# A change to a kernel

A Trainium2 kernel in raw Bass. Each change is traced through the code before it is run; then its result is given, and at the end why.

## The inputs

From the reference program:

~~~python
kernel_name = 'mk_hybrid_d1_jaxref_r8_807b40'
~~~

The reference program's inputs, by name, type and shape:

~~~text
L0_attn_a_x: float32 [2, 2048, 128]
L0_attn_a_w_qkv: float32 [128, 3072]
L0_attn_a_w_conv: float32 [16, 1, 13, 1]
L0_attn_a_w_fc: float32 [1024, 128]
L0_attn_a_b_fc: float32 [128]
L0_attn_b_W_attn: float32 [128, 384]
L0_attn_b_b_attn: float32 [384]
L0_attn_b_W_proj: float32 [128, 128]
L0_attn_b_b_proj: float32 [128]
L0_ffn_w_gate: float32 [352, 128]
L0_ffn_w_up: float32 [352, 128]
L0_ffn_w_down: float32 [128, 352]
~~~

## The kernel

This version passes the check below. Parts that the changes do not touch are left out, as marked.

~~~python
from contextlib import ExitStack
import concourse.bass as bass
from concourse import mybir
F32 = mybir.dt.float32
BF16 = mybir.dt.bfloat16
ALU = mybir.AluOpType
ACT = mybir.ActivationFunctionType
AX = mybir.AxisListType.X
P = 128
B, N = 2, 2048
NT = N // P
TILES = B * NT
# ... lines 13 to 17 left out
WO = 114
WI = WO + 2 * HALO
NW = 3
GRP = NW * WO
NG = -(-N // GRP)
NPAD = NG * GRP + 2 * HALO
HG = 4
U = HG * B
CH = H * DH // P
ITERS = 6
WN = NW * NG
LEAD = 2 * ITERS
F = 352
NWT = 6 * P + F
FK = (P, P, F - 2 * P)
BLK = 16
PN = TILES // 2
QN = TILES // 4
FILL = 4
HB, D = 16, 8
QD = 4
QW = QD * P
RG = 4
HR = HB // RG
VW = D + HR * D
RND = 4194304.0
RND_MIN = RND * (1.0 + 2.0 ** -7)
GATE_BANK, X_BANK, T_BANK, OUT_BANK = 0, 7, 5, 5
# ... lines 46 to 52 stand in the diff
          wg_d, wu_d, wd_d, eye_d, scaled_eye_d, tri_d, blockmask_d, headones_d, rowhead_d, valid_d, centre_d, out_d):
    with ExitStack() as ctx:
        def sb(name, shape, dt=F32):
            return ctx.enter_context(nc.sbuf_tensor(name, shape, dt))
        class Signals(dict):
            def __missing__(self, name):
                self[name] = ctx.enter_context(nc.semaphore(name))
                return self[name]
        s = Signals()
        def need(eng, name, value):
            if not (isinstance(value, int) and value <= 0):
                eng.wait_ge(s[name], value)
        X = sb("X", [P, TILES, P])
        eye_store = sb("eye", [P, P + 2])
        eye = eye_store[:, 0:P]
        stats = sb("stats", [P, TILES, 6])
        mv = sb("mv", [P, TILES, 2])
        ln = sb("ln", [P, 4, TILES])
        lnc = sb("lnc", [P, 5])
        one = lnc[:, 4:5]
        rstd, shift = ln[:, 1, :], ln[:, 3, :]
        arena = sb("arena", [P, HG * B * NG * GRP])
        used = [0]
        def part(n):
            used[0] += n
            return arena[:, used[0] - n:used[0]]
        AT = arena[:, :].rearrange("p (g n) -> p g n", g=HG)
        a_bd, aT_bd, wqkvT = (arena[:, k:k + n].rearrange("p (u c) -> p u c", c=P) for k, n in
# ... lines 81 to 147 left out
        xb = part(QW).rearrange("p (k c) -> p k c", c=P)
        xbT, eq, ek, qk = (part(QW) for _ in range(4))
# ... lines 150 to 155 left out
        state, ynT = ([part(P) for _ in range(2)] for _ in range(2))
        qbd = [t[:, :].rearrange("p (h t) -> p h t", t=QW) for t in (wqkv, qbd1)]
        vbd = [t[:, 0:QD * HB * VW].rearrange("p (k n) -> p k n", k=QD) for t in (early0, early1)]
        ps = ctx.enter_context(nc.psum_tensor("ps", [P, 8, 512], F32))
        psf = ps[:, :, :].rearrange("p a b -> p (a b)")
        def banks(k, n, width):
            return psf[:, k * 512:(k + n) * 512].rearrange("p (u n) -> p u n", n=width)
        def quad_banks(q):
            return banks(2 * (q % 2), 2, 2 * P)
        def pair_bank(g):
            return 4 + g % 4
        def unit(n):
            b, g = divmod(n, HG)
            return b, g, B * g + b
        def of_batch(t, b):
            return t.rearrange("p (g b) c -> p g b c", b=B)[:, :, b, :]
        def score_bank(w):
            return 2 if w < LEAD else 7
        def conv_bank(w):
            return 3 if w < LEAD - 2 else 4 + w % 2
        def ffn_tiles(p, n):
            return p * TILES + n
        def ffn_pairs(p, n):
            return p * PN + n
        def ffn_quads(p, n):
            return p * QN + n
        def x_bank(q):
# ... lines 183 to 188 stand in the diff
        @block.sync
        def _(sp):
            xv = x_d.rearrange("b (t p) c -> p (b t) c", p=P)
            def load_x(q):
                sp.dma_start(X[:, q * QD:(q + 1) * QD, :], xv[:, q * QD:(q + 1) * QD, :]).then_inc(s[f"x_loaded{q}"], 16)
            def load_qk(half):
                for k in range(2):
                    c = k * CH + half * CH // 2
                    sp.dma_start(wqkvT[:, c:c + CH // 2, :],
                                 wqkvT_d[c * P:(c + CH // 2) * P, :].rearrange("(c p) n -> p c n", p=P)).then_inc(s[f"qk_loaded{half}"], 16)
            load_x(0)
            sp.dma_start(eye_store[:, :], eye_d).then_inc(s["eye_loaded"], 16)
            load_x(1)
            load_x(2)
            load_qk(0)
            load_x(3)
            load_x(4)
            load_qk(1)
            for q in range(5, QN):
                load_x(q)
            sp.wait_ge(s["wn_zeroed"], 1)
            for j, w in enumerate((wg_d, wu_d)):
                sp.dma_start(wn[:, 3 * j * P:(3 * j + 2) * P].rearrange("p (c n) -> p c n", n=P),
                             w[0:2 * P, :].rearrange("(c p) n -> p c n", p=P)).then_inc(s["ffn_loaded"], 16)
                sp.dma_start(wn[0:FK[2], (3 * j + 2) * P:(3 * j + 3) * P], w[2 * P:F, :]).then_inc(s["ffn_loaded"], 16)
            sp.dma_start(wn[:, 6 * P:NWT], wd_d).then_inc(s["ffn_loaded"], 16)
            sp.dma_start(band[:, :, :], band_d).then_inc(s["band_loaded"], 16)
# ... lines 216 to 236 left out
        def _(g):
# ... lines 238 to 240 left out
            def ffn(p):
# ... lines 242 to 259 left out
                def step(r):
# ... lines 261 to 263 left out
                    if 0 <= r - 1 < PN:
# ... lines 265 to 324 left out
            def lin_cap(q, t, ready, done):
                g.wait_ge(s[ready], q + 1)
                nc.gpsimd.tensor_scalar(out=t, in0=t, scalar1=1.0, scalar2=0.0, op0=ALU.min, op1=ALU.max).then_inc(s[done], 1)
            def lin_qk(q):
                g.wait_ge(s["lin_kcum_done"], q + 1)
                need(g, "lin_den_done", q)
                tt(out=qk, in0=phq[q % 2], in1=kcum[q % 2], op=ALU.mult).then_inc(s["lin_qk_done"], 1)
            def lin_select(n):
                g.wait_ge(s["lin_raw_copied"], n + 1)
                need(g, "lin_num_done", n - 1)
                nc.gpsimd.affine_select(out=masked[n % 2][:, 8:16, :], in_=raw.rearrange("p (h t) -> p h t", t=P),
                                        pattern=[[0, 8], [1, P]], compare_op=ALU.is_ge, fill=0.0, base=0,
                                        channel_multiplier=-1).then_inc(s["lin_masked_pool"], 1)
            for n in range(TILES):
                if n % QD == 0 and n > 0:
                    layernorm_moments(1, n // QD - 1)
                if n in ATT_FILL:
                    step0(ATT_FILL[n])
            layernorm_moments(1, QN - 1)
            g.wait_ge(s["b_loaded"], 16 * 8)
            for r in range(PN + 3):
                step0(r)
                if r == 16:
                    lin_qk(0)
                finish0(r)
                if r == 15:
                    lin_cap(0, eq, "lin_eq_done", "lin_eq_capped")
# ... lines 352 to 358 stand in the diff
                q, phase = (n + 1) // QD + 1, (n + 1) % QD
# ... lines 360 to 371 stand in the diff
                if n in LIN_FILL:
                    step1(LIN_FILL[n])
            layernorm_moments(3, QN - 1)
            for r in range(PN + 3):
                step1(r)
        @block.scalar
        def _(a):
            act = nc.scalar.activation
            def held(name, value):
                a.wait_ge(s[name], value)
                a.nop(nofuse=True)
            def normalise_tiles(q):
                a.wait_ge(s["moment_step"], (q + 1) * QD)
                for t in range(q * QD, q * QD + 3):
                    last = act(XN[:, t, :], X[:, t, :], ACT.Identity, scale=rstd[:, t:t + 1], bias=shift[:, t:t + 1])
                last.then_inc(s["xn_act"], 1)
            def xnT_copy(q):
                b, t = divmod(q * QD, NT)
                a.wait_ge(s["xnT_done"], q + 1)
                act(xl[:, b, t // 2 * 4:t // 2 * 4 + 2 * QD].rearrange("p (t k) -> p t k", k=2), quad_banks(q)[:, :, P:P + 2],
                    ACT.Copy).then_inc(s["xl_copied"], 1)
                act(XNT[:, b, HALO + t * P:HALO + (t + QD) * P].rearrange("p (k c) -> p k c", c=P), quad_banks(q)[:, :, 0:P],
                    ACT.Copy).then_inc(s["xnT_copied"], 1)
            def product_copy(t, g):
                a.wait_ge(s["pairs_done"], g + 1)
                act(t[:, g % 4 * 4:g % 4 * 4 + 4, :], banks(pair_bank(g), 1, P), ACT.Copy).then_inc(s["pairs_copied_act"], 1)
            def g_copy(t, k, bank):
                a.wait_ge(s["g_done"], k + 1)
                act(t[:, :, k % 2 * HM // 2:(k % 2 + 1) * HM // 2].rearrange("p b (h m) -> p b h m", m=M),
                    ps[:, bank, :].rearrange("p (h b m) -> p b h m", b=B, m=M), ACT.Copy,
# ... lines 402 to 418 left out
            act(aT_bd[:, 0:4, :], banks(0, 1, P), ACT.Copy).then_inc(s["aT_copied"], 1)
            a.wait_ge(s["aT_summed"], 1)
            act(aT_bd[:, 4:8, :], banks(1, 1, P), ACT.Copy).then_inc(s["aT_copied"], 1)
            def weights_copy():
                a.wait_ge(s["wT_done"], 1)
                act(wguT[:, :].rearrange("p (g n) -> p g n", g=2), ps[:, 5:7, 0:F], ACT.Copy)
                act(wdT[:, 0:2, :], ps[:, 7, 0:2 * P].rearrange("p (c n) -> p c n", n=P), ACT.Copy)
                act(wdT[0:FK[2], 2, :], ps[0:FK[2], 7, 2 * P:3 * P], ACT.Copy).then_inc(s["wT_copied"], 1)
            weights_copy()
            def mh_copy(k):
                a.wait_ge(s["mh_done"], k + 1)
                act(Mh[:, CH * k:CH * (k + 1), :], banks(3 * k + 3, 2, P), ACT.Copy).then_inc(s["mh_copied"], 1)
            def newton_y(i, hf):
# ... lines 432 to 434 left out
                act(y[:, 4 * hf:4 * hf + 4, :], banks(hf, 1, P), ACT.Copy, scale=0.25 if i else small[:, 2:3]).then_inc(s["y_copied"], 1)
# ... lines 436 to 438 left out
            def att1_copy(w):
                a.wait_ge(s["conv_done"], w + 1)
                act(AT[:, :, w * WO:(w + 1) * WO], ps[:, conv_bank(w), 0:HG * WO].rearrange("p (g n) -> p g n", g=HG),
                    ACT.Copy).then_inc(s["conv_copied"], 1)
# ... lines 443 to 462 left out
            def att3_copies(n):
                for k in (1, 3):
                    a.wait_ge(s["p3T_done"], 4 * n + k + 1)
                    act(P3T[:, 4 * k:4 * k + 4, :], banks(5, 1, P), ACT.Copy).then_inc(s["p3T_copied_act"], 1)
            def att3_value(n):
                a.wait_ge(s["av_done"], n + 1)
                a.wait_ge(s["s3_recip"], n + 1)
                act(y3[:, unit(n)[2], :], ps[:, 6, 0:P], ACT.Copy, scale=m3[:, 2, n % B:n % B + 1]).then_inc(s["y3_done"], 1)
            def w3_copy(b, k):
                a.wait_ge(s["w3_done"], 3 * b + k + 1)
                act(of_batch((y3T, Fv, W3)[k], b), banks(W3_BANKS[b][k], 1, P), ACT.Copy).then_inc(s["w3_copied"], 1)
# ... lines 474 to 498 left out
            def ffn(p):
# ... lines 500 to 508 left out
                def xT_copy(q):
                    n = ffn_quads(p, q)
                    a.wait_ge(s["fx_T"], n + 1)
                    need(a, "f_up", ffn_tiles(p, (q - 1) * QD))
                    act(xT[q % 2], ps[:, x_bank(q), :].rearrange("p (k c) -> p k c", k=QD), ACT.Copy).then_inc(s["fx_T_copied"], 1)
# ... lines 514 to 518 left out
                def hT_copy(r):
                    n = ffn_pairs(p, r)
                    need(a, "f_down", n - 1)
                    for k in range(2):
                        a.wait_ge(s["fh_T"], 2 * n + k + 1)
                        act(hT[r % 2][:, k, :, :], ps[:, T_BANK + k, 0:3 * P].rearrange("p (c n) -> p c n", c=3),
                            ACT.Copy).then_inc(s["fh_T_copied"], 1)
                def down_copy(r):
                    n = ffn_pairs(p, r)
                    a.wait_ge(s["f_down"], n + 1)
                    act(X[:, 2 * r:2 * r + 2, :], ps[:, T_BANK + 1, 0:2 * P].rearrange("p (k c) -> p k c", k=2), ACT.Copy).then_inc(s["f_x_done"], 1)
                def offset_x(q):
                    n = ffn_quads(p, q)
                    a.wait_ge(s["fx_ratio"], n + 1)
                    need(a, "fx_grid", n)
                    act(xoff[:, :], ps[:, X_BANK, :], ACT.Square, scale=SQ).then_inc(s["fx_offset"], 1)
                    a.wait_ge(s["fx_offset"], 2 * n + 1)
                    act(xoff[:, :], xoff[:, :], ACT.Identity, bias=lnc[:, 3:4]).then_inc(s["fx_offset"], 1)
                def offset_h(r):
                    n = ffn_pairs(p, r)
                    a.wait_ge(s["fh_ratio"], n + 1)
                    need(a, "fh_grid", n - 1)
                    act(hoff[r % 2][:, :].rearrange("p (k n) -> p k n", k=2), up_banks(r), ACT.Square, scale=SQ).then_inc(s["fh_offset"], 1)
                    a.wait_ge(s["fh_offset"], 2 * n + 1)
                    act(hoff[r % 2][:, :], hoff[r % 2][:, :], ACT.Identity, bias=lnc[:, 3:4]).then_inc(s["fh_offset"], 1)
                def step(r):
                    q = (r + FILL) // 2
                    if 0 <= r + 1 < PN:
                        silu(2 * r + 2)
                    if 0 <= r - 2 < PN:
                        hT_copy(r - 2)
                    if 0 <= r + 1 < PN:
                        silu(2 * r + 3)
                    if r % 2 == 0 and 0 < q <= QN:
                        xT_copy(q - 1)
                    if r % 2 == 0 and q < QN:
                        offset_x(q)
                    if r % 2 and q + 1 < QN:
# ... lines 557 to 562 stand in the diff
            (step0, normalise0), (step1, normalise1) = ffn(0), ffn(1)
            def lin_norm(q):
                a.wait_ge(s["moment_step"], 2 * TILES + (q + 1) * QD)
                need(a, "lin_xT_done", q)
                for k in range(QD):
                    t = q * QD + k
                    last = act(xb[:, k, :], X[:, t, :], ACT.Identity, scale=rstd[:, t:t + 1], bias=shift[:, t:t + 1])
                last.then_inc(s["lin_xb_done"], 1)
# ... lines 571 to 581 stand in the diff
            def lin_pk(q):
                a.wait_ge(s["lin_pkT_done"], q + 1)
                need(a, "lin_state_added", lin_states((q - 1) * QD))
                act(pk[q % 2], ps[:, FRONT_A, :].rearrange("p (k c) -> p k c", c=P), ACT.Copy).then_inc(s["lin_pk_copied"], 1)
            def lin_spread(q):
                a.wait_ge(s["lin_rden_done"], q + 1)
                need(a, "lin_rdenT_done", q)
                act(rdenB.rearrange("p (k h i) -> p k h i", k=QD, i=D), rden.unsqueeze(3).broadcast_to([P, QD, HB, D]),
                    ACT.Copy).then_inc(s["lin_rden_spread"], 1)
            def lin_raw(n):
                a.wait_ge(s["lin_s23_done"], n + 1)
                need(a, "lin_masked_pool", n)
                act(raw.rearrange("p (a n) -> p a n", a=2), ps[:, SCORE_BANK + 2:SCORE_BANK + 4, :], ACT.Copy).then_inc(s["lin_raw_copied"], 1)
            def lin_yT(n):
                a.wait_ge(s["lin_num_done"], n + 1)
                need(a, "lin_proj_done", n - 1)
                act(ynT[n % 2], ps[:, NUM_BANK, 0:P], ACT.Copy).then_inc(s["lin_yT_copied"], 1)
            normalise0(0)
            for r in ATT_FILL.values():
                step0(r)
            a.wait_ge(s["b_loaded"], 16 * 8)
            for r in range(PN + 3):
                step0(r)
                if r == 11:
                    lin_norm(0)
# ... lines 607 to 637 stand in the diff
                    step1(LIN_FILL[n])
            for r in range(PN + 3):
                step1(r)
        @block.vector
        def _(v):
            tt, ts, stt = nc.vector.tensor_tensor, nc.vector.tensor_scalar, nc.vector.scalar_tensor_tensor
            reduce, copy, recip = nc.vector.tensor_reduce, nc.vector.tensor_copy, nc.vector.reciprocal
            def tile_stats(p, t):
                nc.vector.bn_stats(out=stats[:, t, :], in_=X[:, t, :]).then_inc(s["stats_raw"], 1)
                v.wait_ge(s["stats_raw"], p * TILES + t + 1)
                nc.vector.bn_aggr(out=mv[:, t, :], in_=stats[:, t, :]).then_inc(s["stats_done"], 1)
            def normalise_tile(q):
                v.wait_ge(s["moment_step"], (q + 1) * QD)
                t = q * QD + 3
                ts(out=XN[:, t, :], in0=X[:, t, :], scalar1=rstd[:, t:t + 1], scalar2=shift[:, t:t + 1],
                   op0=ALU.mult, op1=ALU.add).then_inc(s["xn_dve"], 1)
            def product_copy(t, g):
                v.wait_ge(s["pairs_done"], g + 1)
                copy(out=t[:, g % 4 * 4:g % 4 * 4 + 4, :], in_=banks(pair_bank(g), 1, P)).then_inc(s["pairs_copied_dve"], 1)
            for q in range(QN):
                v.wait_ge(s[f"x_loaded{q}"], 16)
                for t in range(q * QD, (q + 1) * QD):
                    tile_stats(0, t)
                if q > 0:
                    normalise_tile(q - 1)
            product_copy(kqM, 0)
            product_copy(kqM, 1)
            normalise_tile(QN - 1)
# ... lines 666 to 796 left out
            def ffn(p):
# ... lines 798 to 834 left out
                    v.wait_ge(s["f_up"], ffn_tiles(p, 2 * r + 2))
# ... lines 836 to 852 left out
                def step(r):
                    q = (r + FILL) // 2
                    x_new, x_old = r % 2 == 0 and q < QN, r % 2 == 1 and q < QN
                    if 0 <= r < PN:
# ... lines 857 to 861 left out
                    if 0 <= r < PN:
# ... lines 863 to 865 left out
                    if 0 <= r - 1 < PN:
                        move_h(r - 1)
                    if 0 <= r < PN:
# ... lines 869 to 871 left out
                    if 0 <= r < PN:
# ... lines 873 to 875 left out
                    if p == 0 and 0 <= r - 3 < PN:
# ... lines 877 to 879 left out
                    if 0 <= r < PN:
# ... lines 881 to 883 left out
            def lin_phi(q):
                v.wait_ge(s["lin_eq_capped"], q + 1)
                need(v, "lin_qk_done", q - 1)
                stt(out=phq[q % 2], in0=ps[:, FRONT_B, :], scalar=bias_qk[:, 2:3], in1=eq, op0=ALU.add,
                    op1=ALU.max).then_inc(s["lin_phq_done"], 1)
                v.wait_ge(s["lin_ek_capped"], q + 1)
                need(v, "lin_s23_done", (q - 1) * QD)
                stt(out=phk[q % 2], in0=ps[:, FRONT_A, :], scalar=bias_qk[:, 3:4], in1=ek, op0=ALU.add,
                    op1=ALU.max).then_inc(s["lin_phk_done"], 1)
            def lin_scan(q):
                v.wait_ge(s["lin_phk_done"], q + 1)
                need(v, "lin_qk_done", q - 1)
                fresh = q % (NT // QD) == 0
                if not fresh:
                    v.wait_ge(s["lin_kcum_done"], q)
                nc.vector.tensor_tensor_scan(out=kcum[q % 2], data0=one[:, 0:1].broadcast_to([P, QW]), data1=phk[q % 2],
                                             initial=0.0 if fresh else kcum[1 - q % 2][:, QW - 1:QW], op0=ALU.mult,
                                             op1=ALU.add).then_inc(s["lin_kcum_done"], 1)
            def lin_v(q):
                v.wait_ge(s["lin_v_done"], q + 1)
                need(v, "lin_num_done", (q - 1) * QD)
                need(v, "lin_state_added", lin_states((q - 1) * QD))
                tt(out=vbd[q % 2].rearrange("p k (h w) -> p k h w", w=VW)[:, :, :, 0:D],
                   in0=ps[:, FRONT_B, :].rearrange("p (k h j) -> p k h j", k=QD, j=D),
                   in1=bias_v[:, :].rearrange("p (h j) -> p h j", j=D).unsqueeze(1).broadcast_to([P, QD, HB, D]),
                   op=ALU.add).then_inc(s["lin_v_copied"], 1)
            def lin_den(q):
                v.wait_ge(s["lin_den_done"], q + 1)
                ts(out=den, in0=ps[:, FRONT_B, 0:QD * HB].rearrange("p (k h) -> p k h", h=HB), scalar1=1e-6, scalar2=None,
                   op0=ALU.add).then_inc(s["lin_den_copied"], 1)
# ... lines 914 to 923 stand in the diff
                last.then_inc(s["lin_qbd_done"], 1)
            def lin_mask(n):
                v.wait_ge(s["lin_s01_done"], n + 1)
                need(v, "lin_num_done", n - 1)
                tt(out=masked[n % 2][:, 0:8, :], in0=psf[:, SCORE_BANK * QW:(SCORE_BANK + 2) * QW].rearrange("p (h t) -> p h t", t=P),
                   in1=tri[:, :].unsqueeze(1).broadcast_to([P, 8, P]), op=ALU.mult).then_inc(s["lin_masked_dve"], 1)
            def lin_state(n):
                v.wait_ge(s["lin_state_added"], lin_states(n + 1))
                need(v, "lin_num_done", n)
                tt(out=state[(n + 1) % 2], in0=ps[:, STATE_BANK, 0:P], in1=blockmask[:, :], op=ALU.mult).then_inc(s["lin_state_copied"], 1)
            def lin_out(n):
                v.wait_ge(s["lin_proj_done"], n + 1)
                v.wait_ge(s["lin_bias_added"], n // QD + 1)
                tt(out=X[:, n, :], in0=ps[:, NUM_BANK, 0:P], in1=X[:, n, :], op=ALU.add).then_inc(s["lin_x_done"], 1)
            def lin_stats(n):
                v.wait_ge(s["lin_x_done"], n + 1)
                tile_stats(3, n)
            for n in range(TILES):
                v.wait_ge(s["bfc_added"], n // QD + 1)
                att_out(n)
                if n > 0:
                    v.wait_ge(s["att_x_done"], n)
                    tile_stats(1, n - 1)
                if n in ATT_FILL:
                    step0(ATT_FILL[n])
# ... lines 949 to 954 stand in the diff
                    v.wait_ge(s["vbd_zeroed"], 2)
                    ts(out=bias_qk[:, 2:4], in0=bias_qk[:, 0:2], scalar1=1.0, scalar2=None, op0=ALU.add).then_inc(s["lin_bias_qk"], 1)
                if r == 15:
                    v.wait_ge(s["lin_bias_qk"], 1)
                    lin_phi(0)
                if r == 16:
                    lin_scan(0)
# ... lines 962 to 989 stand in the diff
            lin_stats(TILES - 1)
            for r in range(PN + 3):
                step1(r)
        @block.tensor
        def _(pe):
            mm, tp = nc.tensor.matmul, nc.tensor.transpose
            pe.wait_ge(s["eye_loaded"], 16)
            def quad_transposes(q):
                need(pe, "xnT_copied", q - 1)
                need(pe, "xl_copied", q - 1)
                pe.wait_ge(s["xn_act"], q + 1)
                for k in range(QD):
                    if k == 3:
                        pe.wait_ge(s["xn_dve"], q + 1)
                    last = mm(quad_banks(q)[:, k, 0:P + 2], XN[:, q * QD + k, :], eye_store[:, :], start=True, stop=True)
                last.then_inc(s["xnT_done"], 1)
            def pair_products(k, half):
                need(pe, "pairs_copied_dve", 2 * half + 2 if k else 0)
                for c in range(4):
                    for r in range(2):
                        ch, rows = 4 * half + c, slice(DH * r, DH * r + DH)
                        last = mm(banks(pair_bank(2 * half + r), 1, P)[:, c, :], wqkvT[rows, (1 - k) * CH + ch, :],
                                  wqkvT[rows, k * CH + ch, :], start=True, stop=True)
                        if c == 3:
                            last.then_inc(s["pairs_done"], 1)
            def landmark_products(t, bank, half):
                for k in range(8):
# ... lines 1017 to 1046 left out
            for u in range(U):
                last = tp(banks(0, 2, P)[:, u, :], a_bd[:, u, :], eye[:, :])
            last.then_inc(s["aT_done"], 1)
            pe.wait_ge(s["w_quant"], 1)
            for g in range(2):
                for c in range(3):
                    tp(ps[:, 5 + g, c * P:c * P + FK[c]], wq[0:FK[c], (3 * g + c) * P:(3 * g + c + 1) * P],
                       eye[0:FK[c], 0:FK[c]])
            for c in range(3):
                last = tp(ps[0:FK[c], 7, c * P:(c + 1) * P], wq[:, 6 * P + c * P:6 * P + c * P + FK[c]], eye[:, :])
            last.then_inc(s["wT_done"], 1)
            pe.wait_ge(s["sums_done"], 1)
            for k in range(2):
                last = mm(ps[0:1, 2, k * P:(k + 1) * P], small[:, k:k + 1], eye[:, :], start=True, stop=True)
# ... lines 1061 to 1132 left out
            def att3_transposes(n):
                pe.wait_ge(s["s3_exp"], n + 1)
                for k in range(4):
                    need(pe, "p3T_copied_act" if k % 2 else "p3T_copied_dve", 2 * n + k // 2)
                    for t in range(4):
                        last = tp(banks(4 + k % 2, 1, P)[:, t, :], P3[:, (4 * k + t) * P:(4 * k + t + 1) * P], eye[:, :])
# ... lines 1139 to 1147 left out
            def w3_turn(b):
                pe.wait_ge(s["y3_done"], HG * (b + 1))
                need(pe, "w3_copied", 3 * b)
                for g in range(HG):
                    last = tp(banks(W3_BANKS[b][0], 1, P)[:, g, :], y3[:, B * g + b, :], eye[:, :])
# ... lines 1153 to 1201 left out
            def ffn(p):
                def x_transposes(q, r):
                    n = ffn_quads(p, q)
                    pe.wait_ge(s["fx_quant"], n + 1)
                    need(pe, "fh_T_copied", 2 * ffn_pairs(p, min(max(r - 1, 0), PN)))
                    for k in range(QD):
                        last = tp(ps[:, x_bank(q), k * P:(k + 1) * P], xquant[:, k, :], eye[:, :])
# ... lines 1209 to 1218 left out
                def h_transposes(r):
# ... lines 1220 to 1223 left out
                    for k in range(2):
                        if k == 1:
                            need(pe, "f_x_done", n)
                        for c in range(3):
                            last = tp(ps[0:FK[c], T_BANK + k, c * P:(c + 1) * P], hquant[r % 2][:, k, c * P:c * P + FK[c]], eye[:, :])
                        last.then_inc(s["fh_T"], 1)
                def down_mms(r):
                    n = ffn_pairs(p, r)
                    pe.wait_ge(s["fh_T_copied"], 2 * n + 2)
                    for k in range(2):
                        for c in range(3):
                            last = mm(ps[:, T_BANK + 1, k * P:(k + 1) * P], hT[r % 2][0:FK[c], k, c, :], wdT[0:FK[c], c, :],
                                      start=(c == 0), stop=False)
                        last = mm(ps[:, T_BANK + 1, k * P:(k + 1) * P], eye[:, :], X[:, 2 * r + k, :], start=False, stop=True)
                    last.then_inc(s["f_down"], 1)
                def step(r):
                    q = (r + FILL) // 2
                    if 0 <= r + 1 < PN:
                        gate(2 * r + 3)
                    if r % 2 == 0 and 0 < q <= QN:
                        x_transposes(q - 1, r)
                    if 0 <= r + 1 < PN:
                        up(2 * r + 2)
                        up(2 * r + 3)
                    if 0 <= r - 2 < PN:
                        down_mms(r - 2)
                    if 0 <= r + 2 < PN:
                        gate(2 * r + 4)
                    if 0 <= r - 1 < PN:
                        h_transposes(r - 1)
                return step
# ... lines 1255 to 1268 stand in the diff
                for k in range(QD):
                    last = mm(ps[:, FRONT_B, k * P:(k + 1) * P], xbT[:, k * P:(k + 1) * P], wattn[:, 2 * P:3 * P], start=True, stop=True)
                last.then_inc(s["lin_v_done"], 1)
                pe.wait_ge(s["lin_phk_done"], q + 1)
                for k in range(QD):
                    last = tp(ps[:, FRONT_A, k * P:(k + 1) * P], phk[q % 2][:, k * P:(k + 1) * P], eye[:, :])
                last.then_inc(s["lin_pkT_done"], 1)
            def lin_den_mms(q):
                pe.wait_ge(s["lin_qk_done"], q + 1)
                pe.wait_ge(s["lin_v_copied"], q + 1)
                for k in range(QD):
                    last = mm(ps[:, FRONT_B, k * HB:(k + 1) * HB], qk[:, k * P:(k + 1) * P], headones[:, :], start=True, stop=True)
                last.then_inc(s["lin_den_done"], 1)
            def lin_rdenT(q):
                pe.wait_ge(s["lin_rden_spread"], q + 1)
                pe.wait_ge(s["lin_pk_copied"], q + 1)
                for k in range(QD):
                    last = tp(ps[:, FRONT_A, k * P:(k + 1) * P], rdenB[:, k * P:(k + 1) * P], eye[:, :])
                last.then_inc(s["lin_rdenT_done"], 1)
            def lin_scores(n):
                q, k = divmod(n, QD)
                pe.wait_ge(s["lin_qbd_done"], q + 1)
                need(pe, "lin_masked_dve", n)
                for r in range(RG):
                    if r == 2:
                        need(pe, "lin_raw_copied", n)
                    last = mm(ps[:, SCORE_BANK + r, :].rearrange("p (h t) -> p h t", t=P), phk[q % 2][32 * r:32 * r + 32, k * P:(k + 1) * P],
# ... lines 1296 to 1299 left out
            def lin_attend(n):
# ... lines 1301 to 1307 left out
                pe.wait_ge(s["lin_masked_dve"], n + 1)
                pe.wait_ge(s["lin_masked_pool"], n + 1)
                for j in range(HR):
                    for r in range(RG):
                        w = r * HR * VW + 32 * j
                        last = mm(ps[32 * r:32 * r + 32, NUM_BANK, 0:P], vbd[q % 2][:, k, w:w + 32], masked[n % 2][:, r * HR + j, :],
                                  start=fresh and j == 0, stop=j == HR - 1, skip_group_check=True)
                last.then_inc(s["lin_num_done"], 1)
            def lin_state_mm(n):
                q, k = divmod(n, QD)
                pe.wait_ge(s["lin_pk_copied"], q + 1)
                need(pe, "lin_state_copied", lin_states(n))
                mm(ps[:, STATE_BANK, 0:P], pk[q % 2][:, k, :], vbd[q % 2][:, k, :].rearrange("p (h w) -> p h w", w=VW)[:, :, 0:D],
                   start=n % NT == 0, stop=True, skip_group_check=True).then_inc(s["lin_state_added"], 1)
            def lin_proj(n):
                pe.wait_ge(s["lin_yT_copied"], n + 1)
                mm(ps[:, NUM_BANK, 0:P], ynT[n % 2], wproj[:, :], start=True, stop=True).then_inc(s["lin_proj_done"], 1)
            for n in range(TILES):
                if n == 2:
                    w3_fold(1)
                if n == 4:
                    w3_last(1)
                if n % NT == 0:
                    pe.wait_ge(s["w3_copied"], 3 * (n // NT + 1))
                att_out(n)
                if n in ATT_FILL:
                    step0(ATT_FILL[n])
            pe.wait_ge(s["b_loaded"], 16 * 8)
# ... lines 1336 to 1356 stand in the diff
                front = q < TILES // QD
# ... lines 1358 to 1376 stand in the diff
                if r == 1:
                    pe.wait_ge(s["lin_x_done"], TILES)
                step1(r)
_OUT = (B, N, P)
def kernel(**inputs):
    import numpy as np
    import concourse.bacc as bacc
    from concourse.bass_utils import run_bass_kernel_spmd
    w = {k: np.ascontiguousarray(a) for k, a in inputs.items()}
    qkv = w["L0_attn_a_w_qkv"]
    taps = w["L0_attn_a_w_conv"].reshape(H, KW)
    band = np.zeros((WI, H, WO), taps.dtype)
    for t in range(KW):
        for m in range(WO):
            band[m + t, :, m] = taps[:, t]
    eye = np.eye(P, dtype=np.float32)
    token = np.arange(NG * NW)[None, :] * WO - HALO + np.arange(WI)[:, None]
    blockmask = np.kron(np.eye(HB), np.ones((D, D)))
    headones = np.kron(np.eye(HB), np.ones((D, 1)))
    rowhead = np.tile(np.kron(np.eye(HR), np.ones((D, 1))), (RG, 1))
    arrays = {
        "x": w["L0_attn_a_x"], "wqkvT": np.ascontiguousarray(qkv.T), "band": band,
        "wfc": w["L0_attn_a_w_fc"], "bfc": w["L0_attn_a_b_fc"], "wattn": w["L0_attn_b_W_attn"],
        "battn": w["L0_attn_b_b_attn"], "wproj": w["L0_attn_b_W_proj"], "bproj": w["L0_attn_b_b_proj"],
        "wg": w["L0_ffn_w_gate"], "wu": w["L0_ffn_w_up"], "wd": w["L0_ffn_w_down"],
        "eye": np.concatenate([eye, np.kron(np.eye(2, dtype=np.float32), np.ones((SEG, 1), np.float32))], axis=1),
        "scaled_eye": np.stack([7 * eye, 15 * eye, 13 * eye], axis=1),
        "tri": np.triu(np.ones((P, P), np.float32)), "blockmask": blockmask.astype(np.float32),
        "headones": headones.astype(np.float32), "rowhead": rowhead.astype(np.float32),
        "centre": np.eye(WI, WO, -HALO, dtype=np.float32),
# ... lines 1407 to 1415 left out
~~~

## The check

Each version is built for the chip and then run in the instruction-level simulator with its race detector on. The run must end, and the outputs must be finite and agree with the reference within bounds. A version can fail by a data race, a semaphore race, a deadlock, NaN or inf, wrong values, a read of memory that it has not written, or a refusal by the build. The simulator fills memory that was never written with NaN and refuses most reads of bytes that still belong to an earlier tile.

## Change 1, to the kernel above

~~~diff
--- before.py
+++ after.py
@@ -46,7 +46,7 @@
 W3_BANKS = ((0, 1, 2), (3, 0, 1))
 FRONT_A, FRONT_B, SCORE_BANK, STATE_BANK, NUM_BANK = 7, 0, 1, 5, 6
 ATT_FILL = {13: -4, 19: -3, 25: -2, 31: -1}
-LIN_FILL = {28: -4, 29: -3, 30: -2, 31: -1}
+LIN_FILL = {27: -4, 28: -3, 29: -2, 30: -1}
 TIE = 1.0 - 2.0 ** -23
 SQ = (RND / 6.0) ** 0.5
 def build(nc, x_d, wqkvT_d, band_d, wfc_d, bfc_d, wattn_d, battn_d, wproj_d, bproj_d,
@@ -183,6 +183,8 @@
             return T_BANK if q > 0 else GATE_BANK
         def up_banks(r, start=0, width=F):
             return ps[:, 1 + 2 * (r % 2):3 + 2 * (r % 2), start:start + width]
+        def turn_bank(q):
+            return FRONT_B if q == 1 else FRONT_A
         def lin_states(n):
             return n - n // NT if n > 0 else 0
         block = ctx.enter_context(nc.Block())
@@ -352,7 +354,9 @@
                     lin_cap(0, ek, "lin_ek_done", "lin_ek_capped")
                 if r == 16:
                     lin_bias(0)
+            lin_cap(1, eq, "lin_eq_done", "lin_eq_capped")
             lin_select(0)
+            lin_cap(1, ek, "lin_ek_done", "lin_ek_capped")
             layernorm_moments(2, QN - 1)
             lin_bias(1)
             for n in range(TILES):
@@ -360,12 +364,12 @@
                 if n + 1 < TILES:
                     lin_select(n + 1)
                 if q < TILES // QD:
-                    if phase == 1:
+                    if phase == 0:
                         lin_cap(q, eq, "lin_eq_done", "lin_eq_capped")
                         lin_cap(q, ek, "lin_ek_done", "lin_ek_capped")
-                    if phase == 2:
+                    if phase == 1:
                         lin_qk(q)
-                    if phase == 3 and q + 1 < TILES // QD:
+                    if phase == 2 and q + 1 < TILES // QD:
                         lin_bias(q + 1)
                 if n % QD == 1 and n > QD:
                     layernorm_moments(3, n // QD - 1)
@@ -557,6 +561,8 @@
                         normalise(q + 1)
                     if 0 <= r < PN:
                         offset_h(r)
+                    if p == 0 and r == PN + 1:
+                        lin_spread(0)
                     if 0 <= r - 2 < PN:
                         down_copy(r - 2)
                 return step, normalise
@@ -571,11 +577,12 @@
             def lin_xbT(q):
                 a.wait_ge(s["lin_xT_done"], q + 1)
                 need(a, "lin_v_done", q)
-                act(xbT, ps[:, FRONT_A, :], ACT.Copy).then_inc(s["lin_xbT_copied"], 1)
-            def lin_exps(q):
+                act(xbT, ps[:, turn_bank(q), :], ACT.Copy).then_inc(s["lin_xbT_copied"], 1)
+            def lin_exp_q(q):
                 a.wait_ge(s["lin_q_done"], q + 1)
                 need(a, "lin_phq_done", q)
                 act(eq, ps[:, FRONT_B, :], ACT.Exp, bias=bias_qk[:, 0:1]).then_inc(s["lin_eq_done"], 1)
+            def lin_exp_k(q):
                 a.wait_ge(s["lin_k_done"], q + 1)
                 need(a, "lin_phk_done", q)
                 act(ek, ps[:, FRONT_A, :], ACT.Exp, bias=bias_qk[:, 1:2]).then_inc(s["lin_ek_done"], 1)
@@ -607,31 +614,35 @@
                 if r == 14:
                     lin_xbT(0)
                 if r == 15:
-                    lin_exps(0)
+                    lin_exp_q(0)
+                    lin_exp_k(0)
                     lin_norm(1)
                 if r == 16:
                     lin_pk(0)
-                if r == 17:
-                    lin_spread(0)
+            lin_xbT(1)
+            lin_exp_q(1)
             lin_raw(0)
-            lin_xbT(1)
+            lin_exp_k(1)
             for n in range(TILES):
                 q, phase = (n + 1) // QD + 1, (n + 1) % QD
                 if n + 1 < TILES:
                     lin_raw(n + 1)
                 if q < TILES // QD:
                     if phase == 0:
-                        lin_xbT(q)
-                    if phase == 1:
-                        lin_exps(q)
-                    if phase == 2:
+                        lin_exp_q(q)
+                        lin_exp_k(q)
+                    if phase == 1 and n > 0:
                         lin_pk(q)
+                    if phase == 3 and q + 1 < TILES // QD:
+                        lin_xbT(q + 1)
                 lin_yT(n)
-                if q + 1 < TILES // QD and phase == 3:
+                if n == 0:
+                    lin_pk(q)
+                if q + 1 < TILES // QD and phase == 1:
                     lin_norm(q + 1)
                 if q < TILES // QD and phase == 2:
                     lin_spread(q)
-                if n == 27:
+                if n == 26:
                     a.wait_ge(s["lin_qn_done"], QN)
                     normalise1(0)
                 if n in LIN_FILL:
@@ -914,10 +925,11 @@
                 v.wait_ge(s["lin_den_copied"], q + 1)
                 need(v, "lin_rden_spread", q)
                 recip(out=rden, in_=den).then_inc(s["lin_rden_done"], 1)
-            def lin_qbd(q):
+            def lin_qn(q):
                 v.wait_ge(s["lin_rdenT_done"], q + 1)
                 need(v, "lin_num_done", (q - 1) * QD)
                 tt(out=qn[q % 2], in0=ps[:, FRONT_A, :], in1=phq[q % 2], op=ALU.mult).then_inc(s["lin_qn_done"], 1)
+            def lin_qbd(q):
                 v.wait_ge(s["lin_qn_done"], q + 1)
                 for h in range(HR):
                     last = ts(out=qbd[q % 2][:, h, :], in0=qn[q % 2], scalar1=rowhead[:, h:h + 1], scalar2=None, op0=ALU.mult)
@@ -949,6 +961,9 @@
             v.wait_ge(s["att_x_done"], TILES)
             tile_stats(1, TILES - 1)
             for r in range(PN + 3):
+                if r == PN + 2:
+                    lin_qn(0)
+                    lin_qbd(0)
                 step0(r)
                 if r == 14:
                     v.wait_ge(s["b_loaded"], 16 * 8)
@@ -962,28 +977,31 @@
                     lin_v(0)
                 if r == 17:
                     lin_den(0)
-                if r == 18:
-                    lin_qbd(0)
             lin_mask(0)
             for n in range(TILES):
                 q, phase = (n + 1) // QD + 1, (n + 1) % QD
                 if n > 0:
                     lin_out(n - 1)
+                if q < TILES // QD and phase == 3:
+                    lin_qn(q)
                 if n + 1 < TILES:
                     lin_mask(n + 1)
                 if n > 0:
                     lin_stats(n - 1)
                 if q < TILES // QD and phase == 3:
                     lin_qbd(q)
+                if q < TILES // QD and (phase == 0 or n == 0):
+                    lin_phi(q)
                 if q < TILES // QD and phase == 1:
-                    lin_phi(q)
+                    lin_scan(q)
+                    if n > 0:
+                        lin_v(q)
                 if q < TILES // QD and phase == 2:
-                    lin_scan(q)
-                    lin_v(q)
+                    lin_den(q)
                 if (n + 1) % NT:
                     lin_state(n)
-                if q < TILES // QD and phase == 2:
-                    lin_den(q)
+                if n == 0:
+                    lin_v(q)
                 if n in LIN_FILL:
                     step1(LIN_FILL[n])
             lin_out(TILES - 1)
@@ -1255,14 +1273,16 @@
             step0, step1 = ffn(0), ffn(1)
             def lin_transposes(q):
                 pe.wait_ge(s["lin_xb_done"], q + 1)
-                need(pe, "lin_qn_done", q)
+                need(pe, "lin_den_copied" if q == 1 else "lin_qn_done", q)
                 for k in range(QD):
-                    last = tp(ps[:, FRONT_A, k * P:(k + 1) * P], xb[:, k, :], eye[:, :])
+                    last = tp(ps[:, turn_bank(q), k * P:(k + 1) * P], xb[:, k, :], eye[:, :])
                 last.then_inc(s["lin_xT_done"], 1)
-            def lin_qk_mms(q):
+            def lin_q_mm(q):
                 pe.wait_ge(s["lin_xbT_copied"], q + 1)
                 need(pe, "lin_den_copied", q)
                 mm(ps[:, FRONT_B, :], wattn[:, 0:P], xbT, start=True, stop=True).then_inc(s["lin_q_done"], 1)
+            def lin_k_mm(q):
+                need(pe, "lin_qn_done", q)
                 mm(ps[:, FRONT_A, :], wattn[:, P:2 * P], xbT, start=True, stop=True).then_inc(s["lin_k_done"], 1)
             def lin_v_mms(q):
                 pe.wait_ge(s["lin_phq_done"], q + 1)
@@ -1336,21 +1356,24 @@
             for r in range(PN + 3):
                 if r < 2:
                     pe.wait_ge(s["att_x_done"], TILES - 1 + r)
+                if r == 17:
+                    lin_den_mms(0)
                 step0(r)
                 if r == 13:
                     pe.wait_ge(s["fx_moved"], ffn_quads(0, QN))
                     lin_transposes(0)
                 if r == 14:
                     pe.wait_ge(s["f_silu"], ffn_tiles(0, TILES))
-                    lin_qk_mms(0)
+                    lin_q_mm(0)
+                    lin_k_mm(0)
                 if r == 15:
                     lin_v_mms(0)
-                if r == 17:
-                    lin_den_mms(0)
             lin_rdenT(0)
+            lin_transposes(1)
+            lin_q_mm(1)
             pe.wait_ge(s["fh_moved"], ffn_pairs(0, PN))
             lin_scores(0)
-            lin_transposes(1)
+            lin_k_mm(1)
             pe.wait_ge(s["f_x_done"], PN)
             for n in range(TILES):
                 q, phase = (n + 1) // QD + 1, (n + 1) % QD
@@ -1358,19 +1381,22 @@
                 if n + 1 < TILES:
                     lin_scores(n + 1)
                 if front and phase == 0:
-                    lin_transposes(q)
-                if front and phase == 1:
-                    lin_qk_mms(q)
+                    lin_q_mm(q)
+                    lin_k_mm(q)
+                if front and phase == 1 and n > 0:
+                    lin_v_mms(q)
                 if front and phase == 2:
-                    lin_v_mms(q)
-                if front and phase == 3:
-                    lin_rdenT(q)
+                    lin_den_mms(q)
+                if front and phase == 3 and q + 1 < TILES // QD:
+                    lin_transposes(q + 1)
                 lin_attend(n)
                 if (n + 1) % NT:
                     lin_state_mm(n)
+                if n == 0:
+                    lin_v_mms(q)
+                lin_proj(n)
                 if front and phase == 2:
-                    lin_den_mms(q)
-                lin_proj(n)
+                    lin_rdenT(q)
                 if n in LIN_FILL:
                     step1(LIN_FILL[n])
             for r in range(PN + 3):
~~~

### Trace

1. Hunks in order.
   - `LIN_FILL` moves from n = 28..31 to 27..30, which runs the second FFN's steps r = -4..-1 one trip earlier on every engine.
   - `turn_bank` puts the q = 1 transposes in FRONT_B (bank 0) instead of FRONT_A (bank 7).
   - Pool: the caps for q = 1 move before the loop. The later caps, `lin_qk` and `lin_bias` move one phase earlier.
   - ACT: `lin_spread(0)` moves inside step r = 17, `lin_exps` splits into q and k parts, and xbT, pk, norm and `normalise1(0)` move earlier.
   - DVE: `lin_qbd` splits into `lin_qn` and `lin_qbd`; phi, scan, v and den move earlier.
   - PE: `lin_qk_mms` splits, `lin_den_mms(0)` goes before `step0(17)`, and the transposes, v, den and rdenT move.

2. Prologue: can `lin_den_mms(0)` before `step0(17)` hang? It needs lin_qk_done 1 (Pool at r = 16, after DVE's `lin_scan(0)`) and lin_v_copied 1 (DVE at r = 16). DVE's `lin_den(0)` at r = 17 then gives rden, and ACT's `lin_spread(0)` takes it before `down_copy(15)`. PE's `down_mms(15)` waits for `hT_copy(15)`, which ACT issues earlier in that same step. DVE's `lin_qn(0)` at r = 18 waits for lin_rdenT_done 1, which PE issues after `step0(18)`; PE has no r = 18 work that needs DVE's `step0(18)`. The chain terminates. Whether rdenB overlaps an FFN buffer lies in lines left out.

3. Bank 0 for q = 1. `lin_transposes(1)` waits for lin_den_copied 1, so the DVE read of den(0) is over. ACT copies the bank, and `lin_q_mm(1)` overwrites it only after `pe.wait_ge(s["lin_xbT_copied"], q + 1)` = 2. Bank 7 is rewritten by `lin_k_mm(1)` after lin_qn_done 1, which is DVE's read of rdenT(0). Both banks are ordered.

4. First trips, n = 0 to 2.
   - PE at n = 0: scores(1), attend(0), state_mm(0), v_mms(1), proj(0).
   - v_mms(1) needs phq_done 2 and phk_done 2. DVE's phi(1) follows mask(1), whose scores(1) are already issued. Pool's caps need only exp_q(1) and exp_k(1), which ACT issues before the loop.
   - DVE's v(1) comes after state(0), and state_mm(0) precedes v_mms(1) on PE.
   - At n = 1, den_mms(1) needs qk_done 2 and v_copied 2, both produced in n = 0. rdenT(1) comes after proj(1), and spread(1) comes after yT(1).
   - At n = 2, transposes(2) waits for qn_done 2, which DVE issues before mask(3). No cycle appears.

5. Middle, n = 3 to 6 with q = 2. phi(2) now runs at n = 3 and writes phk[0]. Could scores(3) still read it? `need(v, "lin_s23_done", (q - 1) * QD)` asks for 4, and scores(3) makes it 4. For v(2) at n = 4, the waits for num_done 4 and `lin_states(4)` = 4 cover vbd[0]. pk(2) also waits for 4 states. `lin_qn(2)` at n = 6 waits for num_done 4, which covers tiles 0..3, the readers of qbd[0]; qbd follows qn with its own wait on qn_done.

6. Batch boundary: at n = 15 no state is made. `lin_states(16)` is 15, exactly the additions made by then, so pk(5) and v(5) at n = 16 are met. The last front is q = 7: den at n = 25, qn at n = 26. `normalise1(0)` at n = 26 keeps its wait for lin_qn_done 8, which DVE reaches in that trip.

7. Fill steps and banks. r = -4 at n = 27 uses bank 7, whose last front read is qn(7) at n = 26, on DVE. r = -2 at n = 29 uses bank 0 for x_transposes(0) and gate(0); den(7) read it at n = 25. These two close.

8. r = -1 now runs at n = 30. Its PE step satisfies `if 0 <= r + 1 < PN`, so it issues gate(1), then `up(2 * r + 2)` and `up(2 * r + 3)`, i.e. up(0) and up(1). `up_banks(0)` is `ps[:, 1:3, ...]`, so banks 1 and 2. SCORE_BANK is 1, and scores(31) were put in banks 1..4 at the start of this same trip, because n + 1 = 31 < 32. Has DVE finished reading them?

9. The reader is `lin_mask(31)`, issued by DVE at n = 30 over `psf[:, SCORE_BANK * QW:(SCORE_BANK + 2) * QW]`, banks 1 and 2. It increments lin_masked_dve to 32. PE between scores(31) and up(0):
   - scores(31) waited for lin_masked_dve 31, that is mask(30).
   - attend(30) waits for lin_masked_dve 31 and lin_masked_pool 31.
   - state_mm(30) waits for state_copied 29.
   - proj(30) waits for yT_copied 31.

   None requires 32. Before the change, r = -1 came at n = 31 after attend(31), whose `pe.wait_ge(s["lin_masked_dve"], n + 1)` asked for 32. Moving the fill took that edge away.

10. Does an indirect edge exist? gate(1) may wait for silu(0), which ACT issues after raw(31); that orders the raw read of banks 3 and 4 but not DVE's mask(31). If attend(30) waits for out(29), that op comes just before mask(31) on DVE and says nothing of mask(31). The fx_quant and fx_T_copied chain for q = 0 belongs to r = -4..-2, finished with DVE work of earlier trips. The bodies of `gate` and `up` are left out; guards for FFN reuse of banks 1 and 2 would concern FFN readers. The Trainium skill says TensorE and VectorE touching the same PSUM bank and quadrant need a semaphore by bank, since the hardware does not arbitrate.

11. Weighing: the front-end reshuffle in steps 2 to 6 closes at each printed wait, with no cycle and no lost bank guard. The fault is up(0)/up(1) overwriting banks 1 and 2 with no order against mask(31). In time the mask probably finishes first, so values would likely be right, but the race detector should report unordered PSUM accesses. A pass would need an unseen guard in the lines left out. The forecast is a data race.

Verdict before the run: it fails with a data race (chance of passing: 27 in 100).

### Result

The version failed with a data race.

~~~text
PsumBankConflict: PSUM bank conflict (core 0): PE WRITE(ps) and the earlier DVE READ(ps) both use PSUM bank 1, partitions 0-31, and nothing orders them: the earlier instruction is DVE instruction #873 and engine PE is only synchronized with DVE instructions through #872.
Prior Instruction I-4353 : DVE TensorTensor wait:S[lin_num_done]>=30 out=[dt.float32@arena_set+9728:[[16416, 128], [1, 1024]]] in=[dt.float32@ps_set+512:[[4096, 128], [1, 1024]], dt.float32@XN_set+768:[[4096, 128], [0, 8], [1, 128]]] op=AluOpType.mult  update:S[lin_masked_dve]++1
Current Instruction I-8250 :  PE Matmult wait:S[fh_moved]>=16 out=[dt.float32@ps_set+512:[[4096, 128], [1, 352]]] in=[dt.float32@wguT_set+352:[[704, 128], [1, 352]], dt.float32@xnt_set:[[4128, 128], [1, 128]]] start_tensor_calc=True stop_tensor_calc=True tile_size=(128, 128) tile_position=(0, 0)  update:S[f_up]++1
~~~

## Trying a fix

Steps 8 to 10 found this fault. DVE #873, waiting `lin_num_done` >= 30, is `lin_mask(31)` reading bank 1; PE's I-8250 is `up(0)`, synchronized only through #872. PE needs `lin_masked_dve` = 32 before fill -1, which also covers bank 2.

~~~diff
--- before.py
+++ after.py
@@ -1398,4 +1398,6 @@
                 if front and phase == 2:
                     lin_rdenT(q)
+                if n == TILES - 2:
+                    pe.wait_ge(s["lin_masked_dve"], TILES)
                 if n in LIN_FILL:
                     step1(LIN_FILL[n])
~~~

The wait holds PE at n = 30 until mask(31) has finished, so both bank reads precede `up(0)` and `up(1)`. Its producer needs scores(31), attend(29) and proj(29), all issued earlier on PE, so no cycle shows. DVE's fill -2 now precedes mask(31) and could need PE's fill -1 only through left-out lines, which is unlikely. An SBUF overlap from the earlier fills, or a later fault that this stop hid, is the larger risk. Chance of passing: 82 in 100.

The patched version passed the check.

The run confirms that the new wait orders `lin_mask(31)` before `up(0)` and `up(1)` and that the program ends; the patched version was not run on a chip. It cures the fault. All of the change's moves stay, but `gate(1)`, issued first in that fill, now waits too, so its possible overlap with the mask is given up. The forecast's word on left-out dependencies was a guess; no hang came. The printed `step` of PE shows a narrower place: for p == 1 and r == -1 the same wait could stand between `gate(2 * r + 3)` and `up(2 * r + 2)`, which would leave `gate(1)` free of it. That version was not run.

## Why change 1 failed

The deciding rule is the Trainium skill's on PSUM: TensorE and VectorE on one bank and quadrant need a semaphore, as hardware does not arbitrate. If they overlap, a chip reports a collision, and the colliding reader mostly gets wrong data. Whether they would overlap in time on a chip was not tested.

Before the change, fill -1 followed `lin_attend(31)`, whose own wait for the DVE mask protected both banks.

The trace in hindsight. The forecast of a data race was right, and steps 8 and 9 decided it; their counts hold when recounted.

Step 10 rested on the left-out bodies of `gate` and `up` and on an unprinted wait in `lin_attend`. The result settles its doubt: no unseen guard ordered the pair, and the message's count fits its remark that an edge from out(29) would stop just short of mask(31). Step 2 left open whether rdenB overlaps an FFN buffer; the patched version's pass reports no such fault in the simulator. No second fault showed.

To carry over. When prefetched work is moved earlier in a software-pipelined loop, list the PSUM banks it touches. Check that every earlier access by another engine to the same bank and quadrant is ordered before it, by a direct wait or through a chain of waits, counting the semaphore values at the new place. A wait that guarded it from the following trip no longer counts.
